# A change to a kernel

A Trainium2 kernel in raw Bass. Each change is traced through the code before it is run; then its result is given, and at the end why.

## The inputs

From the reference program:

~~~python
kernel_name = 'mk_conv_preact_d1_conv_nhwc384_r2_3da043'
_drawn_inputs = setup_inputs
def setup_inputs(seed: int=0):
    np.random.seed(seed)
    _w = jnp.asarray
    def _rec_inputs():
        import jax
        import jax.numpy as jnp
        _gk = jax.random.key(seed)
        x = 0.0001064 + 1 * jax.random.normal(jax.random.fold_in(_gk, 1), (2, 128, 128, 192), jnp.float32)
        return x
    x = _rec_inputs()
    def _L0_conv_setup():
        import jax, jax.numpy as jnp
        import numpy as np
        WINDOW = (1, 5, 20)
        FILL = 1.0
        def box_sum(x, axis, w):
            if w == 1:
                return x
            lo = w // 2
            hi = w - lo - 1
            xm = jnp.moveaxis(x, axis, -1)
            shp = xm.shape
            xr = xm.reshape(-1, 1, shp[-1])
            k = jnp.ones((1, 1, w), x.dtype)
            y = jax.lax.conv_general_dilated(xr, k, window_strides=(1,), padding=[(lo, hi)])
            return jnp.moveaxis(y.reshape(shp), -1, axis)
        key = jax.random.key(seed)
        x = jax.random.normal(key, (2, 128, 128, 192), dtype=jnp.float32)
        return {'x': x}
    _L0_conv_all = _L0_conv_setup()
    _L0_conv_in = {k: v for k, v in _L0_conv_all.items() if k in ()}
    del _L0_conv_all
    return {'x': x}
def setup_inputs(seed=0):
    import zlib
    import numpy as np
    out = dict(_drawn_inputs(seed))
    spreads = {}
    factors = {}
    for name, (base, spread) in spreads.items():
        noise = np.random.default_rng([zlib.crc32(name.encode()), seed]).standard_normal(out[name].shape)
        drawn = base * np.exp(spread * noise) if base else spread * noise
        out[name] = jnp.asarray(drawn.astype(out[name].dtype))
    for name, factor in factors.items():
        out[name] = (out[name] * factor).astype(out[name].dtype)
    return out
~~~

## The kernel

This version passes the check below. Parts that the changes do not touch are left out, as marked.

~~~python
from contextlib import ExitStack
import concourse.bass as bass
from concourse import mybir
F32 = mybir.dt.float32
ALU = mybir.AluOpType
ACT = mybir.ActivationFunctionType
AX = mybir.AxisListType
BATCH, ROWS, W, C = 2, 128, 128, 192
GROUPS = 32
GC = C // GROUPS
W_WIN, C_WIN = 5, 20
W_LO = W_WIN // 2
C_LO = C_WIN // 2
C_HI = C_WIN - C_LO - 1
EPS = 1e-5
TINY = 1e-26
PAIR = 2
PCOLS = PAIR * C
CHUNKS = PCOLS // 128
DUO = 2
DROWS = DUO * PAIR
DCOLS = DUO * PCOLS
STEP_DUOS = 2
STEP = STEP_DUOS * DROWS
STEPS = ROWS // STEP
DUOS = ROWS // DROWS
TOTAL = BATCH * DUOS
LAST = TOTAL - 1
SPAN = [(max(128 * j - C_HI, 0), min(128 * (j + 1) + C_LO, PCOLS)) for j in range(CHUNKS)]
SPAN_AT = [sum(b - a for a, b in SPAN[:j]) for j in range(CHUNKS + 1)]
SPANS = SPAN_AT[CHUNKS]
RAW = 15
RAW_DUOS = RAW * STEP_DUOS
FIRST_FILL = RAW_DUOS - 2
SLOTS = RAW + STEPS
HALF = STEPS // 2
XC2_SLOT, S2_SLOT, LATE_SLOTS = HALF, HALF + 2, 2
SUM_SLOT, MORE_SLOT = HALF + 4, RAW + HALF
RING_SLOT, RING_SLOTS = MORE_SLOT + 1, 3
FIRST_SUMMED = DUOS + 2
SUM_RING = 2
PITCH = C + C_LO
REACH = PITCH + C
BLOCKS = (REACH + C_WIN - 1) // C_WIN
LINE = BLOCKS * C_WIN
PADDED = PAIR * PITCH + C_WIN
LOADS = 8
LOAD_STEPS = STEPS // LOADS
LOAD_DUOS = LOAD_STEPS * STEP_DUOS
TAIL = 2
BOX_AHEAD = 2
SQUARE_AHEAD = 3
CENTRE_AHEAD = 4
SWAPPED = RAW_DUOS - BOX_AHEAD
XC_RINGS, RATIO_RINGS = (2, 3), (2, 3)
U_RING, Q_RING = 2, 2
LATE_RING = LATE_SLOTS * STEP_DUOS
EARLY_BLOCK = ROWS // LOADS
LATE_SETS = ((0, 2), (2, 4), (4, 8))
SET_AT = (0, 4, 2)
SET_FROM = (7, 11, 20)
SET_DUO, SET_LATE_DUO = (5, 5, 3), (5, 5, 6)
TRIPLES = (2 * LOADS, 2 * len(LATE_SETS))
WEIGHTS = (TRIPLES[0], 8)
COUNT = tuple(ROWS * GC // n for n in WEIGHTS)
JOIN_AT, MEAN_AT, VAR_AT = 29, 29, 30
EDGES = [(w, W_LO + 1 + min(w, W - 1 - w)) for w in (0, 1, W - 2, W - 1)]
COEFS = 1 + len(EDGES)
def window_ratio_kernel(nc, x, out):
    ctx = ExitStack()
    with ctx:
        sb = lambda name, shape: ctx.enter_context(nc.sbuf_tensor(name, shape, F32))
        ps = lambda name: ctx.enter_context(nc.psum_tensor(name, [128, DUO, 512], F32))
        sem = lambda name: ctx.enter_context(nc.semaphore(name))
# ... lines 75 to 93 left out
        def weighted(a):
            (rows, lanes), (group, groups), (step, _) = a.ap
            return bass.AP(a.tensor, a.offset, [[rows, lanes], [group, groups], [step, 2], [2 * step, 2], [2 * step, 2]])
# ... lines 97 to 100 left out
        S, U, D, N = ps("S"), ps("U"), ps("D"), ps("N")
# ... lines 102 to 128 left out
        dve_own = sem("dve_own")
# ... lines 130 to 133 left out
        dev_ready = sem("dev_ready")
        dev_squared = sem("dev_squared")
        mean_sum_ready = sem("mean_sum_ready")
        mean_in_psum = sem("mean_in_psum")
        late_mean_in_psum = sem("late_mean_in_psum")
        offsets_in_psum = sem("offsets_in_psum")
        ssq_ready = sem("ssq_ready")
        var_in_psum = sem("var_in_psum")
        mean_ready = sem("mean_ready")
        b20_ready = sem("b20_ready")
        inv_ready = sem("inv_ready")
        group_var_ready = sem("group_var_ready")
        root_ready = sem("root_ready")
        scale_ready = sem("scale_ready")
        scaled_ready = sem("scaled_ready")
        squares_ready = sem("squares_ready")
        scanned = sem("scanned")
        of_20_ready = sem("of_20_ready")
        added = [sem(f"added{i}") for i in range(RATIO_RINGS[1])]
        xc_ready = sem("xc_ready")
        xc2_ready = sem("xc2_ready")
        first_xc_ready = sem("first_xc_ready")
        first_xc2_ready = sem("first_xc2_ready")
        s_ready = sem("s_ready")
        u_ready = sem("u_ready")
        s2_ready = sem("s2_ready")
        us_ready = sem("us_ready")
# ... lines 161 to 166 left out
        ratio_ready = sem("ratio_ready")
        out_ready = sem("out_ready")
        tail_d_ready = sem("tail_d_ready")
        tail_r0_ready = sem("tail_r0_ready")
        tail_q_ready = sem("tail_q_ready")
        tail_n_ready = sem("tail_n_ready")
        tail_t_ready = sem("tail_t_ready")
        tail_ratio_ready = sem("tail_ratio_ready")
        tail_ready = [sem("tail_ready0"), sem("tail_ready1")]
        stored = [sem("stored0"), sem("stored1")]
        block = ctx.enter_context(nc.Block())
        def batch(n):
            return n // DUOS
        def is_raw(n):
            return n < RAW_DUOS
        def d_prev(n):
            return n - 2 if n <= SWAPPED else n - 1
        def d_bank(n):
            return S if n < SWAPPED and n % 2 or n == LAST else D
        def n_bank(n):
            return U if n == LAST else N
        def raw_bank(n):
            if n < FIRST_FILL:
                return (S, N)[n % 2]
            return (U, S)[n - FIRST_FILL]
        def raw_bank_free(n):
            return max([k + 1 for k in range(n) if raw_bank(k) is raw_bank(n)], default=0)
        def slot(n):
            t = n % DUOS // STEP_DUOS
            if batch(n) == 0:
                return RAW + t
            return t if t < HALF else RAW + t - HALF
        def summed(n):
            return FIRST_SUMMED <= n < TOTAL
        def nth_summed(n):
            return n - FIRST_SUMMED
        def accumulated(n):
            return DUOS <= n < TOTAL - STEP_DUOS
        def in_tail(n):
            return n >= TOTAL - TAIL
        def nth_pair(n, i):
            return (n - TOTAL + TAIL) * DUO + i + 1
        def own_pairs(n):
            return 1 if summed(n) else DUO
        def added_at(n):
            return 16 * ((n - DUOS) // RATIO_RINGS[1] + 1)
        def wait_added(eng, n):
            eng.wait_ge(added[(n - DUOS) % RATIO_RINGS[1]], added_at(n))
        def x_rows(n, duos=1):
            first = slot(n) * STEP + n % STEP_DUOS * DROWS
            return xs[:, first:first + duos * DROWS, :]
        def x_flat(n):
            return x_rows(n).rearrange("p r c -> p (r c)")
        def raw_box(n, duos=1):
            flat = xs[:, 0:RAW * STEP, :].rearrange("p r c -> p (r c)")
            return flat[:, n * DCOLS:(n + duos) * DCOLS]
        def late(first, n):
            return raw_box(first * STEP_DUOS + n % LATE_RING)
        def xc_of(n):
            if batch(n):
                return late_rings[:, n % XC_RINGS[1], :]
            return xc[:, n % XC_RINGS[0], :]
        def ratio_of(n):
            if batch(n):
                return late_rings[:, XC_RINGS[1] + n % RATIO_RINGS[1], :]
            return ratio[:, n % RATIO_RINGS[0], :]
        def ratio_prev(n):
            m = n - RATIO_RINGS[batch(n)]
            return m if m >= 0 and batch(m) == batch(n) else None
        def xc2_of(n):
            return xc_of(n) if is_raw(n) else late(XC2_SLOT, n)
        def s2_of(n):
            return raw_box(n) if is_raw(n) else late(S2_SLOT, n)
        def dram_rows(t, n, duos=1):
            b = batch(n)
            first = (n - b * DUOS) * DROWS
            return t[b, first:first + duos * DROWS, :, :].rearrange("h w c -> w h c")
        def pairs(a):
            return a.rearrange("p (a b) -> p a b", b=PCOLS)
        def in_bank(bank):
            return bank[:, :, 0:PCOLS]
        def wait_loaded1(eng, j):
            eng.wait_ge(loaded1[j], 16 * 2 * (LATE_SETS[j][1] - LATE_SETS[j][0]))
        @block.sync
        def _(sp):
            def load(n, duos, arrived):
                sp.dma_start(x_rows(n, duos), dram_rows(x, n, duos)).then_inc(arrived, 16)
            def load1(t):
                arrived = next(loaded1[j] for j, (a, b) in enumerate(LATE_SETS) if a <= t % HALF < b)
                load(DUOS + STEP_DUOS * t, STEP_DUOS, arrived)
            def store(t):
                n = STEP_DUOS * t
                if t >= 2:
                    sp.wait_ge(stored[t % 2], 16 * (t // 2))
                if accumulated(n):
                    later = n + STEP_DUOS - 1 + RATIO_RINGS[1]
                    if later >= TOTAL:
                        sp.wait_ge(tail_t_ready, 2 * nth_pair(later - 1, 0) - 1)
                        wait_added(sp, n + STEP_DUOS - 1)
                    elif in_tail(later):
                        sp.wait_ge(tail_t_ready, 2 * nth_pair(later, 0) - 1)
                    else:
                        sp.wait_ge(t1_ready, later + 1)
                else:
                    sp.wait_ge(out_ready, n + STEP_DUOS)
                sp.dma_start(dram_rows(out, n, STEP_DUOS), x_rows(n, STEP_DUOS)).then_inc(stored[t % 2], 16)
            load(0, STEP_DUOS, first_loaded)
            load(STEP_DUOS, LOAD_DUOS - STEP_DUOS, loaded0[0])
            for j in range(1, LOADS):
                load(j * LOAD_DUOS, LOAD_DUOS, loaded0[j])
            for t in range(STEPS):
                if t < HALF:
                    sp.wait_ge(n_ready, STEP_DUOS * (t + 1))
                    load1(t)
                if 0 < t <= HALF:
                    sp.wait_ge(stored[(t - 1) % 2], 16 * ((t - 1) // 2 + 1))
                    load1(HALF + t - 1)
                store(t)
            for t in range(STEPS, BATCH * STEPS - 1):
                store(t)
            sp.wait_ge(out_ready, DUOS + DUO)
            sp.dma_start(dram_rows(out, LAST - 1), x_rows(LAST - 1)).then_inc(stored[1], 16)
            for i in range(DUO):
                first = ROWS - DROWS + i * PAIR
                sp.wait_ge(tail_ready[i], 1)
                sp.dma_start(out[BATCH - 1, first:first + PAIR, :, :].rearrange("h w c -> w h c"),
                             x_rows(LAST)[:, i * PAIR:(i + 1) * PAIR, :]).then_inc(stored[0], 16)
            sp.wait_ge(stored[0], 16 * (BATCH * STEPS // 2 + DUO))
            sp.wait_ge(stored[1], 16 * (BATCH * STEPS // 2))
        @block.gpsimd
        def _(pool):
            own = [0]
            def band(ap, conditions):
                nc.gpsimd.memset(ap, 1.0).then_inc(pool_own, 1)
                own[0] += 1
                for base, channel, pattern in conditions:
                    pool.wait_ge(pool_own, own[0])
                    nc.gpsimd.affine_select(out=ap, in_=ap, compare_op=ALU.is_ge, fill=0.0, base=base,
                                            pattern=pattern, channel_multiplier=channel)\
                      .then_inc(pool_own, 1)
                    own[0] += 1
            def banded(j, r):
                first, end = SPAN[j]
                g0, g1 = max(first, r * C), min(end, (r + 1) * C)
                f0, f1 = max(128 * j, r * C) - 128 * j, min(128 * (j + 1), (r + 1) * C) - 128 * j
                if g0 >= g1 or f0 >= f1:
                    return
                at, cols = SPAN_AT[j] + g0 - first, g1 - g0
                inside = [(g0 - 128 * j + C_HI, -1, [[1, cols]]), (128 * j - g0 + C_LO, 1, [[-1, cols]])]
                row = [(-f0, 1, [[0, cols]])] * (f0 > 0) + [(f1 - 1, -1, [[0, cols]])] * (f1 < 128)
                band(b20[:, at:at + cols], inside + row)
            band(b5[:, :], [(W_LO, -1, [[1, W]]), (W_LO, 1, [[-1, W]])])
            pool.wait_ge(pool_own, own[0])
            nc.gpsimd.memset(averager[0][:, :], 1.0 / (TRIPLES[0] * 128)).then_inc(bands_ready, 1)
            for j in range(CHUNKS):
                for r in range(PAIR):
                    banded(j, r)
            pool.wait_ge(pool_own, own[0])
            nc.gpsimd.memset(averager[1][:, :], 1.0 / (WEIGHTS[1] * 128)).then_inc(bands_ready, 1)
            def centre(n):
                b = batch(n)
                m = n - XC_RINGS[b]
                if m < b * DUOS:
                    if n == DUOS:
                        for i in range(RING_SLOTS):
                            t = RING_SLOT + i - RAW
                            pool.wait_ge(stored[t % 2], 16 * (t // 2 + 1))
                elif is_raw(m):
                    pool.wait_ge(u_ready, m + 1)
                else:
                    pool.wait_ge(xc2_ready, m + 1)
                    pool.wait_ge(s_ready, m + 1 - RAW_DUOS)
                mean = mean_c[:, :, :].rearrange("p r c -> p (r c)").unsqueeze(1).to_broadcast([128, DUO, PCOLS])
                if n == DUOS:
                    for i in range(DUO):
                        nc.gpsimd.tensor_tensor(pairs(xc_of(n))[:, i, :], pairs(x_flat(n))[:, i, :], mean[:, i, :],
                                                ALU.subtract).then_inc((first_xc_ready, xc_ready)[i], 1)
                    return
                nc.gpsimd.tensor_tensor(pairs(xc_of(n)), pairs(x_flat(n)), mean, ALU.subtract)\
                  .then_inc(xc_ready, 1)
            def finish(n):
                if in_tail(n):
                    for i in range(DUO if n < LAST else 1):
                        pool.wait_ge(tail_ratio_ready, nth_pair(n, i))
                        nc.gpsimd.tensor_tensor(pairs(x_flat(n))[:, i, :], pairs(x_flat(n))[:, i, :],
                                                pairs(ratio_of(n))[:, i, :], ALU.add)\
                          .then_inc(out_ready if n < LAST else tail_ready[0], 1)
                    return
                pool.wait_ge(ratio_ready, n + 1)
                if accumulated(n):
                    pool.dma_start(x_flat(n), ratio_of(n), accum_op=ALU.add).then_inc(added[(n - DUOS) % RATIO_RINGS[1]], 16)
                    return
                nc.gpsimd.tensor_tensor(x_flat(n), x_flat(n), ratio_of(n), ALU.add)\
                  .then_inc(out_ready, 1)
            def normalise(n):
                k = nth_summed(n)
                if k >= SUM_RING:
                    pool.wait_ge(squares_ready, k - SUM_RING + 1)
                else:
                    pool.wait_ge(scale_ready, 1)
                pool.wait_ge(xc_ready, n + 1)
                pair = xc_of(n)[:, PCOLS:2 * PCOLS].rearrange("p (r c) -> p r c", r=PAIR)
                nc.gpsimd.tensor_tensor(rows_of(padded[k % SUM_RING][:, C_LO:PADDED]), pair,
                                        scale_c.rearrange("p (r c) -> p r c", r=PAIR), ALU.mult)\
                  .then_inc(scaled_ready, 1)
            def add_sums(n):
                k = nth_summed(n)
                pool.wait_ge(scanned, k + 1)
                if k >= SUM_RING:
                    pool.wait_ge(d_ready, n - SUM_RING + 1)
                nc.gpsimd.tensor_tensor(of_20[k % SUM_RING].rearrange("p (r c) -> p r c", r=PAIR), rows_of(heads[k % SUM_RING]),
                                        rows_of(ends[k % SUM_RING]), ALU.add).then_inc(of_20_ready, 1)
            def clear_sums():
                pool.wait_ge(n_ready, (SUM_SLOT + 2) * STEP_DUOS)
                nc.gpsimd.memset(sums[:, 0:SUM_RING * PADDED], 0.0).then_inc(pool_own, 1)
                nc.gpsimd.memset(restart, 1.0).then_inc(pool_own, 1)
                pool.wait_ge(pool_own, own[0] + 2)
                nc.gpsimd.memset(restart.rearrange("p (a b) -> p a b", b=C_WIN)[:, :, 0], 0.0).then_inc(bands_ready, 1)
            pool.wait_ge(first_loaded, 16)
# ... lines 386 to 390 left out
            for n in range(TOTAL):
# ... lines 392 to 402 left out
                if summed(n + BOX_AHEAD):
                    add_sums(n + BOX_AHEAD)
                if m != DUOS:
                    finish(n)
                if m == FIRST_SUMMED:
                    normalise(m)
        @block.scalar
        def _(act):
            def keep_raw(n):
                act.wait_ge(raw_in_psum, n + 1)
                nc.scalar.activation(pairs(raw_box(n)), in_bank(raw_bank(n)), ACT.Copy).then_inc(raw_kept, 1)
            def square_xc(n):
                if n == DUOS:
                    act.wait_ge(first_xc_ready, 1)
                    act.wait_ge(u_ready, n - LATE_RING + 1)
                    nc.scalar.activation(pairs(xc2_of(n))[:, 0, :], pairs(xc_of(n))[:, 0, :], ACT.Square)\
                      .then_inc(first_xc2_ready, 1)
                    act.wait_ge(xc_ready, n + 1)
                    nc.scalar.activation(pairs(xc2_of(n))[:, 1, :], pairs(xc_of(n))[:, 1, :], ACT.Square)\
                      .then_inc(xc2_ready, 1)
                    return
                act.wait_ge(xc_ready, n + 1)
                if n == RAW_DUOS:
                    act.wait_ge(n_ready, (XC2_SLOT + LATE_SLOTS) * STEP_DUOS)
                if not is_raw(n) and not is_raw(n - LATE_RING):
                    act.wait_ge(u_ready, n - LATE_RING + 1)
                own = own_pairs(n) * PCOLS
                nc.scalar.activation(xc2_of(n)[:, 0:own], xc_of(n)[:, 0:own], ACT.Square).then_inc(xc2_ready, 1)
            def square_line(n):
                k = nth_summed(n)
                act.wait_ge(scaled_ready, k + 1)
                act.wait_ge(us_ready, n)
                if k:
                    act.wait_ge(scanned, k)
                nc.scalar.activation(squares_ps, padded[k % SUM_RING], ACT.Square).then_inc(squares_ready, 1)
            def keep_u(n):
                act.wait_ge(u_ready, n + 1)
                if n >= U_RING:
                    act.wait_ge(d_ready, n - U_RING + 1)
                own = own_pairs(n)
                nc.scalar.activation(pairs(u[:, n % U_RING, :])[:, 0:own, :], in_bank(U)[:, 0:own, :], ACT.Copy)\
                  .then_inc(us_ready, 1)
            def square_s(n):
                if n == RAW_DUOS:
                    act.wait_ge(n_ready, (S2_SLOT + LATE_SLOTS) * STEP_DUOS)
                if not is_raw(n - LATE_RING):
                    act.wait_ge(n_ready, n - LATE_RING + 1)
                act.wait_ge(s_ready, n - RAW_DUOS + 1)
                nc.scalar.activation(pairs(s2_of(n)), in_bank(S), ACT.Square).then_inc(s2_ready, 1)
            def square_raw(t):
                n = STEP_DUOS * t
                act.wait_ge(edges_ready, 1 + (t > 0))
                boxes = pairs(raw_box(n, STEP_DUOS))
                for j in range(CHUNKS):
                    chunk = slice(128 * j, 128 * (j + 1))
                    ins = nc.scalar.activation(boxes[:, :, chunk], boxes[:, :, chunk], ACT.Square,
                                               bias=offsets[:, j, 0:1])
                ins.then_inc(s2_ready, STEP_DUOS)
            def square_box(n):
                if n >= TOTAL:
                    return
                if not is_raw(n):
                    square_s(n)
                elif n % STEP_DUOS == 0:
                    square_raw(n // STEP_DUOS)
            def take_root(n):
                act.wait_ge(d_ready, n + 1)
                if n >= Q_RING:
                    act.wait_ge(t2_ready, n - Q_RING + 1)
                nc.scalar.activation(pairs(q[:, n % Q_RING, :]), in_bank(d_bank(n)), ACT.Abs_reciprocal_sqrt, bias=-TINY)\
                  .then_inc(r0_ready, 1)
            def square_root(n):
                act.wait_ge(r0_ready, n + 1)
                nc.scalar.activation(q[:, n % Q_RING, :], q[:, n % Q_RING, :], ACT.Square).then_inc(q_ready, 1)
            def roots_by_pairs(n):
                act.wait_ge(t2_ready, n - Q_RING + 1)
                for i in range(DUO):
                    if i == 0:
                        act.wait_ge(tail_d_ready, n - TOTAL + TAIL + 1)
                    else:
                        act.wait_ge(d_ready, n + 1)
                    of_pair = pairs(q[:, n % Q_RING, :])[:, i, :]
                    nc.scalar.activation(of_pair, d_bank(n)[:, i, 0:PCOLS], ACT.Abs_reciprocal_sqrt, bias=-TINY)\
                      .then_inc(tail_r0_ready, 1)
                    act.wait_ge(tail_r0_ready, nth_pair(n, i))
                    nc.scalar.activation(of_pair, of_pair, ACT.Square).then_inc(tail_q_ready, 1)
            act.wait_ge(b5d_ready, 1)
            nc.scalar.activation(q[:, 0, 0:1], c1_row[:, 0:1], ACT.Abs_reciprocal_sqrt)
            for n in range(FIRST_FILL + 1):
                keep_raw(n)
            act.wait_ge(dev_ready, 1)
            nc.scalar.activation(dev[0], dev[0], ACT.Square).then_inc(dev_squared, 1)
            square_xc(0)
            keep_raw(FIRST_FILL + 1)
            square_xc(1)
            keep_u(0)
            act.wait_ge(inv_ready, 1)
            for j in range(CHUNKS):
                cols = slice(SPAN_AT[j], SPAN_AT[j + 1])
                ins = nc.scalar.activation(b20_r[0][:, cols], b20[:, cols], ACT.Copy, scale=inv_var[:, j:j + 1])
            ins.then_inc(b20_ready, 1)
            square_xc(2)
            square_raw(0)
            for n in range(TOTAL):
                if in_tail(n):
# ... lines 508 to 511 left out
                if n + BOX_AHEAD < TOTAL:
                    keep_u(n + BOX_AHEAD)
                if n + SQUARE_AHEAD < TOTAL:
                    square_xc(n + SQUARE_AHEAD)
                if summed(n + SQUARE_AHEAD):
                    square_line(n + SQUARE_AHEAD)
                square_box(n + BOX_AHEAD)
                if n == VAR_AT:
                    act.wait_ge(group_var_ready, 1)
                    nc.scalar.activation(root_ps, dev_sum[:, :], ACT.Abs_reciprocal_sqrt)
                    nc.scalar.activation(mean_sum[:, :], dev_sum[:, :], ACT.Abs_reciprocal_sqrt).then_inc(root_ready, 1)
        @block.tensor
        def _(pe):
            def box5(bank, rows, weights, own=DUO, wait_second=None):
                for i in range(own):
                    if i and wait_second:
                        wait_second()
                    for j in range(CHUNKS):
                        chunk, at = slice(128 * j, 128 * (j + 1)), i * PCOLS + 128 * j
                        mm = nc.tensor.matmul(bank[:, i, chunk], rows[:, at:at + 128], weights[:, :],
                                              start=True, stop=True)
                return mm
            def box20(bank, data, b, own=DUO, pair_ready=None):
                for i in range(own):
                    for j, (first, end) in enumerate(SPAN):
                        at = i * PCOLS + 128 * j
                        mm = nc.tensor.matmul(bank[:, i, first:end], data[:, at:at + 128],
                                              b20_r[b][:, SPAN_AT[j]:SPAN_AT[j + 1]], start=j == 0,
                                              stop=j == CHUNKS - 1, skip_group_check=True)
                    if pair_ready and i == 0:
                        mm.then_inc(pair_ready, 1)
                return mm
            def box_raw(n):
                if n == 0:
                    pe.wait_ge(first_loaded, 16)
                elif n == STEP_DUOS or n % LOAD_DUOS == 0:
                    pe.wait_ge(loaded0[n // LOAD_DUOS], 16)
                if raw_bank_free(n):
                    pe.wait_ge(raw_kept, raw_bank_free(n))
                box5(raw_bank(n), x_flat(n), b5).then_inc(raw_in_psum, 1)
            def box_s(n):
                pe.wait_ge(xc_ready, n + 1)
                if is_raw(n - 1):
                    pe.wait_ge(t1_ready, SWAPPED)
                else:
                    pe.wait_ge(s2_ready, n)
                if n == VAR_AT + BOX_AHEAD + 1:
                    pe.wait_ge(scale_ready, 1)
                box5(S, xc_of(n), b5).then_inc(s_ready, 1)
            def box_u(n):
                if n == DUOS:
                    pe.wait_ge(first_xc2_ready, 1)
                else:
                    pe.wait_ge(xc2_ready, n + 1)
                if n:
                    pe.wait_ge(us_ready, n)
                else:
                    pe.wait_ge(raw_kept, FIRST_FILL + 1)
                if n == MEAN_AT + BOX_AHEAD + 1:
                    pe.wait_ge(ssq_ready, 2)
                second = (lambda: pe.wait_ge(xc2_ready, n + 1)) if n == DUOS else None
                box5(U, xc2_of(n), b5d, own_pairs(n), second).then_inc(u_ready, 1)
            def sum_d(n):
                pe.wait_ge(us_ready, n + 1)
                if n == LAST:
                    pe.wait_ge(s2_ready, n + 1)
                elif d_prev(n) >= 0:
                    pe.wait_ge(t1_ready, d_prev(n) + 1)
                if n == 1:
                    pe.wait_ge(raw_kept, RAW_DUOS)
                mm = box20(d_bank(n), u[:, n % U_RING, :], batch(n), own_pairs(n), tail_d_ready if in_tail(n) else None)
                if summed(n):
                    k = nth_summed(n)
                    pe.wait_ge(of_20_ready, k + 1)
                    mm = nc.tensor.matmul(d_bank(n)[:, 1, 0:PCOLS], b5d[:, :], of_20[k % SUM_RING], start=True, stop=True)
                mm.then_inc(d_ready, 1)
            def sum_n(n):
                pe.wait_ge(s2_ready, n + 1)
                if n == LAST:
                    pe.wait_ge(us_ready, n + 1)
                elif n:
                    pe.wait_ge(ratio_ready, n)
                else:
                    pe.wait_ge(edges_ready, 2)
                if n == VAR_AT:
                    average_squares(1)
                box20(n_bank(n), s2_of(n), batch(n), DUO, tail_n_ready if in_tail(n) else None).then_inc(n_ready, 1)
            def average_block(j):
                pe.wait_ge(block_measured, j + 1)
                return nc.tensor.matmul(means_ps, averager[0][:, :], triples[0][:, :, 2 * j:2 * j + 2, :],
                                        start=j == 0, stop=j == LOADS - 1)
            def average_late_means():
                pe.wait_ge(us_ready, MEAN_AT + BOX_AHEAD + 1)
                pe.wait_ge(mean_sum_ready, 1)
                return nc.tensor.matmul(mean_ps[1], averager[1][:, :], mean_sum[:, :], start=True, stop=True)
            def average_squares(b):
                pe.wait_ge(ssq_ready, b + 1)
                flat = ssq_c[:, :, :].rearrange("p r c -> p (r c)")
                for j in range(CHUNKS):
                    out, cols = (var_ps[1][:, j:j + 1], 1) if b else (var_wide_ps[:, j, :], 128)
                    mm = nc.tensor.matmul(out, flat[:, 128 * j:128 * (j + 1)], averager[0][:, 0:cols],
                                          start=True, stop=True)
                if b:
                    by_group = ssq_c[:, 0, :].rearrange("p (g c) -> p g c", g=GROUPS)
                    mm = nc.tensor.matmul(group_var_ps, averager[0][:, :], by_group[:, :, 0], start=True, stop=True)
                return mm
            def spread_offsets():
                flat = mean_c[:, :, :].rearrange("p r c -> p (r c)")
                for j in range(CHUNKS):
                    mm = nc.tensor.matmul(offsets_wide_ps[:, j, :], flat[0:1, 128 * j:128 * (j + 1)], coefs,
                                          start=True, stop=True)
                return mm
# ... lines 624 to 641 left out
            for n in range(TOTAL):
                if n == 0 or n == DUOS:
                    pe.wait_ge(b20_ready, batch(n) + 1)
                sum_d(n)
                if n + BOX_AHEAD < TOTAL:
# ... lines 647 to 653 left out
        def _(dve):
            own = [0]
            def link(ins):
                own[0] += 1
                ins.then_inc(dve_own, 1)
                dve.wait_ge(dve_own, own[0])
            def measure(b, j, g):
                of_group = slice(g * GC, (g + 1) * GC)
                if b:
                    halves = xs[:, 0:2 * RAW * STEP, :].rearrange("p (a r) c -> p a r c", a=2)
                    a, end = LATE_SETS[j]
                    rows = halves[:, :, STEP * a:STEP * end, of_group]
                    to = triples[b][:, g, SET_AT[j]:SET_AT[j] + 2, :]
                    return nc.vector.bn_stats(to.rearrange("p a b -> p (a b)"), rows)
                first = RAW * STEP + EARLY_BLOCK * j
                rows = xs[:, first:first + EARLY_BLOCK, of_group]
                to = triples[b][:, g:g + 1, 2 * j:2 * j + 2, :]
                return nc.vector.bn_stats(to.rearrange("p g a b -> p (g a b)"), rows)
            def sum_m2(b):
                nc.vector.tensor_reduce(m2_sum[b], triples[b][:, :, :, 2], AX.X, ALU.add)
            def spread_mean(b):
                mean_g = mean_ps[b].unsqueeze(2)
                for r in range(PAIR):
                    ins = nc.vector.tensor_copy(mean_c[:, r, :].rearrange("p (g c) -> p g c", g=GROUPS),
                                                mean_g.to_broadcast([128, GROUPS, GC]))
                ins.then_inc(mean_ready, 1)
            def deviate(b, to):
                return nc.vector.tensor_tensor(to, triples[b][:, :, :, 1],
                                               mean_ps[b].unsqueeze(2).to_broadcast([128, GROUPS, TRIPLES[b]]),
                                               ALU.subtract)
            def spread_late():
                dve.wait_ge(late_mean_in_psum, 1)
                dve.wait_ge(xc_ready, DUOS)
                spread_mean(1)
                deviate(1, late_dev[:, :, :])
                link(deviate(1, dev[1]))
                squares = nc.vector.tensor_tensor(late_dev[:, :, :], late_dev[:, :, :], dev[1], ALU.mult)
                sum_m2(1)
                own[0] += 1
                squares.then_inc(dve_own, 1)
                dve.wait_ge(dve_own, own[0])
                sum_squares(1, late_dev[:, :, :])
            def sum_squares(b, squares):
                by_channel = lambda a: a.unsqueeze(2).to_broadcast([128, GROUPS, GC])
                if b:
                    link(nc.vector.tensor_reduce(dev_sum[:, :], weighted(squares), AX.XYZ, ALU.add))
                else:
                    link(nc.vector.tensor_reduce(dev_sum[:, :], squares, AX.X, ALU.add))
                for r in range(PAIR):
                    ins = nc.vector.scalar_tensor_tensor(ssq_c[:, r, :].rearrange("p (g c) -> p g c", g=GROUPS),
                                                         by_channel(dev_sum[:, :]), float(COUNT[b]),
                                                         by_channel(m2_sum[b]), ALU.mult, ALU.add)
                ins.then_inc(ssq_ready, 1)
            def fold_variance(b):
                link(nc.vector.tensor_scalar(inv_var[:, :], var_ps[b], 1.0 / COUNT[0], EPS, ALU.mult, ALU.add))
                return nc.vector.reciprocal(inv_var[:, :], inv_var[:, :])
            def scale_late_bands():
                link(fold_variance(1))
                for j in range(CHUNKS):
                    cols = slice(SPAN_AT[j], SPAN_AT[j + 1])
                    ins = nc.vector.tensor_scalar(b20[:, cols], b20[:, cols], inv_var[:, j:j + 1], None, ALU.mult)
                ins.then_inc(b20_ready, 1)
                fold_group_variance()
            def fold_group_variance():
                link(nc.vector.tensor_scalar(group_var_ps, group_var_ps, 1.0 / COUNT[0], EPS, ALU.mult, ALU.add))
                nc.vector.tensor_copy(dev_sum[:, :], group_var_ps).then_inc(group_var_ready, 1)
            def spread_scale():
                root = mean_sum[:, :]
                dve.wait_ge(root_ready, 1)
                link(nc.vector.tensor_tensor(newton_ps, root_ps, dev_sum[:, :], ALU.mult))
                link(nc.vector.tensor_tensor(newton_ps, newton_ps, root, ALU.mult))
                link(nc.vector.tensor_scalar(newton_ps, newton_ps, -0.5, 1.5, ALU.mult, ALU.add))
                link(nc.vector.tensor_tensor(root, newton_ps, root, ALU.mult))
                dve.wait_ge(stored[0], 16 * (HALF // 2 + 1))
                for r in range(PAIR):
                    ins = nc.vector.tensor_copy(scale_c[:, r * C:(r + 1) * C].rearrange("p (g c) -> p g c", g=GROUPS),
                                                root.unsqueeze(2).to_broadcast([128, GROUPS, GC]))
                ins.then_inc(scale_ready, 1)
            def sum_windows(n):
                k = nth_summed(n)
                dve.wait_ge(squares_ready, k + 1)
                if k == 0:
                    dve.wait_ge(bands_ready, 3)
                if k >= SUM_RING:
                    dve.wait_ge(of_20_ready, k - SUM_RING + 1)
                end, head = ends[k % SUM_RING], heads[k % SUM_RING]
                nc.vector.tensor_tensor_scan(end[:, 0:LINE][:, ::-1], restart, squares_ps[:, 0:LINE][:, ::-1], 0.0,
                                             ALU.mult, ALU.add)
                nc.vector.tensor_tensor_scan(head[:, 0:REACH], squares_ps[:, C_WIN - 1:C_WIN - 1 + REACH],
                                             restart[:, 0:REACH], 0.0, ALU.add, ALU.mult).then_inc(scanned, 1)
            def keep_offsets():
                link(nc.vector.tensor_copy(offsets[:, :, :], offsets_ps))
            def mend_edges(n, duos):
                boxes = raw_box(n, duos).rearrange("p (n j w) -> p n j w", j=CHUNKS, w=128)
                half = len(EDGES) // 2
                for first, w in ((1, 0), (1 + half, W - half)):
                    edge = boxes[:, :, :, w:w + half]
                    add = offsets_ps[:, :, first:first + half].unsqueeze(1).to_broadcast([128, duos * DUO, CHUNKS, half])
                    ins = nc.vector.tensor_tensor(edge, edge, add, ALU.add)
                ins.then_inc(edges_ready, 1)
            def wait_kept(n):
                if accumulated(n):
                    wait_added(dve, n)
                else:
                    dve.wait_ge(out_ready, n + 1)
            def quotient(n, behind_t1=None, before_ratio=None):
                if summed(n + 2):
                    sum_windows(n + 2)
                dve.wait_ge(q_ready, n + 1)
                if ratio_prev(n) is not None:
                    wait_kept(ratio_prev(n))
                t1 = pairs(ratio_of(n))
                nc.vector.scalar_tensor_tensor(t1, in_bank(d_bank(n)), -TINY, pairs(q[:, n % Q_RING, :]),
                                               ALU.add, ALU.mult).then_inc(t1_ready, 1)
                if behind_t1:
                    behind_t1()
                dve.wait_ge(n_ready, n + 1)
                nc.vector.scalar_tensor_tensor(in_bank(N), in_bank(N), TINY, pairs(q[:, n % Q_RING, :]),
                                               ALU.add, ALU.mult).then_inc(t2_ready, 1)
                if before_ratio:
                    before_ratio()
                dve.wait_ge(t1_ready, n + 1)
                dve.wait_ge(t2_ready, n + 1)
                nc.vector.scalar_tensor_tensor(t1, t1, 2.0, in_bank(N), ALU.add, ALU.mult).then_inc(ratio_ready, 1)
            def quotient_by_pairs(n):
                q_of, t1, t2 = pairs(q[:, n % Q_RING, :]), pairs(ratio_of(n)), in_bank(n_bank(n))
                rows = pairs(x_flat(n))
                wait_kept(ratio_prev(n))
                for i in range(DUO):
                    dve.wait_ge(tail_q_ready, nth_pair(n, i))
                    nc.vector.scalar_tensor_tensor(t1[:, i, :], d_bank(n)[:, i, 0:PCOLS], -TINY, q_of[:, i, :],
                                                   ALU.add, ALU.mult).then_inc(tail_t_ready, 1)
                    if i == 0:
                        dve.wait_ge(tail_n_ready, n - TOTAL + TAIL + 1)
                    else:
                        dve.wait_ge(n_ready, n + 1)
                    nc.vector.scalar_tensor_tensor(t2[:, i, :], t2[:, i, :], TINY, q_of[:, i, :], ALU.add, ALU.mult)\
                      .then_inc(tail_t_ready, 1)
                for i in range(DUO):
                    dve.wait_ge(tail_t_ready, 2 * nth_pair(n, i))
                    to = t1 if n < LAST or i == 0 else t2
                    nc.vector.scalar_tensor_tensor(to[:, i, :], t1[:, i, :], 2.0, t2[:, i, :], ALU.add, ALU.mult)\
                      .then_inc(tail_ratio_ready, 1)
                if n == LAST:
                    dve.wait_ge(tail_ratio_ready, nth_pair(LAST, 1))
                    nc.vector.tensor_tensor(rows[:, 1, :], rows[:, 1, :], t2[:, 1, :], ALU.add).then_inc(tail_ready[1], 1)
            link(nc.vector.memset(c1_row[:, :], float(W_WIN)))
            for w, c1 in EDGES:
# ... lines 802 to 812 left out
            for j in range(LOADS):
                dve.wait_ge(loaded0[j], 16)
                for g in range(GROUPS):
                    ins = measure(0, j, g)
                ins.then_inc(block_measured, 1)
            dve.wait_ge(block_measured, LOADS)
            dve.wait_ge(mean_in_psum, 1)
            dve.wait_ge(raw_kept, FIRST_FILL)
            link(nc.vector.tensor_reduce(mean_ps[0], means_ps[:, :, :, 1], AX.X, ALU.add))
            spread_mean(0)
            deviate(0, dev[0]).then_inc(dev_ready, 1)
            sum_m2(0)
            dve.wait_ge(dev_squared, 1)
            sum_squares(0, dev[0])
            dve.wait_ge(offsets_in_psum, 1)
            keep_offsets()
            dve.wait_ge(bands_ready, 2)
            dve.wait_ge(var_in_psum, 1)
            fold_variance(0).then_inc(inv_ready, 1)
            mend_edges(0, STEP_DUOS)
            dve.wait_ge(u_ready, 2)
            nc.vector.tensor_copy(pairs(u[:, 1, :]), in_bank(U)).then_inc(us_ready, 1)
            dve.wait_ge(raw_kept, RAW_DUOS)
            mend_edges(STEP_DUOS, RAW_DUOS - STEP_DUOS)
            unmeasured = [(j, g) for j in range(len(LATE_SETS)) for g in range(GROUPS)]
            for n in range(TOTAL - TAIL):
                if n == JOIN_AT:
                    for j, g in unmeasured:
                        ins = measure(1, j, g)
                    unmeasured = []
                    link(ins)
                    nc.vector.tensor_reduce(mean_sum[:, :], weighted(triples[1][:, :, :, 1]), AX.XYZ, ALU.add)\
                      .then_inc(mean_sum_ready, 1)
                quotient(n, behind_t1=spread_late if n == MEAN_AT else None,
                         before_ratio=scale_late_bands if n == VAR_AT else None)
                if n == VAR_AT:
                    spread_scale()
                for j in range(len(LATE_SETS)):
                    if n == SET_FROM[j]:
                        wait_loaded1(dve, j)
                arrived = [(j, g) for j, g in unmeasured if n >= SET_FROM[j]]
                if arrived:
                    j = arrived[0][0]
                    for j, g in arrived[:(SET_DUO if n < SWAPPED else SET_LATE_DUO)[j]]:
                        ins = measure(1, j, g)
                        unmeasured.remove((j, g))
            for n in range(TOTAL - TAIL, TOTAL):
                quotient_by_pairs(n)
def kernel(x):
    import numpy as np
    import concourse.bacc as bacc
    from concourse.bass_utils import run_bass_kernel_spmd
    nc = bacc.Bacc("TRN2", target_bir_lowering=False, num_devices=1, dynamic_dma_scratch_size=1024)
    x = np.ascontiguousarray(x)
    x_dram = nc.dram_tensor("x", x.shape, F32, kind="ExternalInput").ap()
    out_dram = nc.dram_tensor("out", x.shape, F32, kind="ExternalOutput").ap()
    window_ratio_kernel(nc, x_dram, out_dram)
    r = run_bass_kernel_spmd(nc, [{"x": x}], core_ids=[0])
    return r.results[0]["out"]
~~~

## The check

Each version is built for the chip and then run in the instruction-level simulator with its race detector on. The run must end, and the outputs must be finite and agree with the reference within bounds. A version can fail by a data race, a semaphore race, a deadlock, NaN or inf, wrong values, a read of memory that it has not written, or a refusal by the build. The simulator fills memory that was never written with NaN and refuses most reads of bytes that still belong to an earlier tile.

## Change 1, to the kernel above

~~~diff
--- before.py
+++ after.py
@@ -59,7 +59,7 @@
 LATE_SETS = ((0, 2), (2, 4), (4, 8))
 SET_AT = (0, 4, 2)
 SET_FROM = (7, 11, 20)
-SET_DUO, SET_LATE_DUO = (5, 5, 3), (5, 5, 6)
+SET_DUO, SET_MORE, SET_LATE_DUO = (5, 5, 3), 4, (5, 5, 6)
 TRIPLES = (2 * LOADS, 2 * len(LATE_SETS))
 WEIGHTS = (TRIPLES[0], 8)
 COUNT = tuple(ROWS * GC // n for n in WEIGHTS)
@@ -140,6 +140,7 @@
         ssq_ready = sem("ssq_ready")
         var_in_psum = sem("var_in_psum")
         mean_ready = sem("mean_ready")
+        dev_used = sem("dev_used")
         b20_ready = sem("b20_ready")
         inv_ready = sem("inv_ready")
         group_var_ready = sem("group_var_ready")
@@ -173,6 +174,7 @@
         tail_t_ready = sem("tail_t_ready")
         tail_ratio_ready = sem("tail_ratio_ready")
         tail_ready = [sem("tail_ready0"), sem("tail_ready1")]
+        last_stored = sem("last_stored")
         stored = [sem("stored0"), sem("stored1")]
         block = ctx.enter_context(nc.Block())
         def batch(n):
@@ -247,6 +249,11 @@
             return bank[:, :, 0:PCOLS]
         def wait_loaded1(eng, j):
             eng.wait_ge(loaded1[j], 16 * 2 * (LATE_SETS[j][1] - LATE_SETS[j][0]))
+        def store_last_pair(eng, i, done):
+            first = ROWS - DROWS + i * PAIR
+            eng.wait_ge(tail_ready[i], 1)
+            eng.dma_start(out[BATCH - 1, first:first + PAIR, :, :].rearrange("h w c -> w h c"),
+                          x_rows(LAST)[:, i * PAIR:(i + 1) * PAIR, :]).then_inc(done, 16)
         @block.sync
         def _(sp):
             def load(n, duos, arrived):
@@ -286,12 +293,9 @@
                 store(t)
             sp.wait_ge(out_ready, DUOS + DUO)
             sp.dma_start(dram_rows(out, LAST - 1), x_rows(LAST - 1)).then_inc(stored[1], 16)
-            for i in range(DUO):
-                first = ROWS - DROWS + i * PAIR
-                sp.wait_ge(tail_ready[i], 1)
-                sp.dma_start(out[BATCH - 1, first:first + PAIR, :, :].rearrange("h w c -> w h c"),
-                             x_rows(LAST)[:, i * PAIR:(i + 1) * PAIR, :]).then_inc(stored[0], 16)
-            sp.wait_ge(stored[0], 16 * (BATCH * STEPS // 2 + DUO))
+            store_last_pair(sp, 0, stored[0])
+            sp.wait_ge(stored[0], 16 * (BATCH * STEPS // 2 + 1))
+            sp.wait_ge(last_stored, 16)
             sp.wait_ge(stored[1], 16 * (BATCH * STEPS // 2))
         @block.gpsimd
         def _(pool):
@@ -337,7 +341,7 @@
                     pool.wait_ge(xc2_ready, m + 1)
                     pool.wait_ge(s_ready, m + 1 - RAW_DUOS)
                 mean = mean_c[:, :, :].rearrange("p r c -> p (r c)").unsqueeze(1).to_broadcast([128, DUO, PCOLS])
-                if n == DUOS:
+                if n % DUOS == 0:
                     for i in range(DUO):
                         nc.gpsimd.tensor_tensor(pairs(xc_of(n))[:, i, :], pairs(x_flat(n))[:, i, :], mean[:, i, :],
                                                 ALU.subtract).then_inc((first_xc_ready, xc_ready)[i], 1)
@@ -412,9 +416,10 @@
                 act.wait_ge(raw_in_psum, n + 1)
                 nc.scalar.activation(pairs(raw_box(n)), in_bank(raw_bank(n)), ACT.Copy).then_inc(raw_kept, 1)
             def square_xc(n):
-                if n == DUOS:
-                    act.wait_ge(first_xc_ready, 1)
-                    act.wait_ge(u_ready, n - LATE_RING + 1)
+                if n % DUOS == 0:
+                    act.wait_ge(first_xc_ready, batch(n) + 1)
+                    if n:
+                        act.wait_ge(u_ready, n - LATE_RING + 1)
                     nc.scalar.activation(pairs(xc2_of(n))[:, 0, :], pairs(xc_of(n))[:, 0, :], ACT.Square)\
                       .then_inc(first_xc2_ready, 1)
                     act.wait_ge(xc_ready, n + 1)
@@ -495,7 +500,6 @@
             square_xc(0)
             keep_raw(FIRST_FILL + 1)
             square_xc(1)
-            keep_u(0)
             act.wait_ge(inv_ready, 1)
             for j in range(CHUNKS):
                 cols = slice(SPAN_AT[j], SPAN_AT[j + 1])
@@ -520,6 +524,7 @@
                     act.wait_ge(group_var_ready, 1)
                     nc.scalar.activation(root_ps, dev_sum[:, :], ACT.Abs_reciprocal_sqrt)
                     nc.scalar.activation(mean_sum[:, :], dev_sum[:, :], ACT.Abs_reciprocal_sqrt).then_inc(root_ready, 1)
+            store_last_pair(act, 1, last_stored)
         @block.tensor
         def _(pe):
             def box5(bank, rows, weights, own=DUO, wait_second=None):
@@ -559,8 +564,8 @@
                     pe.wait_ge(scale_ready, 1)
                 box5(S, xc_of(n), b5).then_inc(s_ready, 1)
             def box_u(n):
-                if n == DUOS:
-                    pe.wait_ge(first_xc2_ready, 1)
+                if n % DUOS == 0:
+                    pe.wait_ge(first_xc2_ready, batch(n) + 1)
                 else:
                     pe.wait_ge(xc2_ready, n + 1)
                 if n:
@@ -568,8 +573,8 @@
                 else:
                     pe.wait_ge(raw_kept, FIRST_FILL + 1)
                 if n == MEAN_AT + BOX_AHEAD + 1:
-                    pe.wait_ge(ssq_ready, 2)
-                second = (lambda: pe.wait_ge(xc2_ready, n + 1)) if n == DUOS else None
+                    pe.wait_ge(dev_used, 1)
+                second = (lambda: pe.wait_ge(xc2_ready, n + 1)) if n % DUOS == 0 else None
                 box5(U, xc2_of(n), b5d, own_pairs(n), second).then_inc(u_ready, 1)
             def sum_d(n):
                 pe.wait_ge(us_ready, n + 1)
@@ -688,10 +693,9 @@
                 deviate(1, late_dev[:, :, :])
                 link(deviate(1, dev[1]))
                 squares = nc.vector.tensor_tensor(late_dev[:, :, :], late_dev[:, :, :], dev[1], ALU.mult)
+                squares.then_inc(dev_used, 1)
                 sum_m2(1)
-                own[0] += 1
-                squares.then_inc(dve_own, 1)
-                dve.wait_ge(dve_own, own[0])
+                dve.wait_ge(dev_used, 1)
                 sum_squares(1, late_dev[:, :, :])
             def sum_squares(b, squares):
                 by_channel = lambda a: a.unsqueeze(2).to_broadcast([128, GROUPS, GC])
@@ -743,6 +747,9 @@
                                              restart[:, 0:REACH], 0.0, ALU.add, ALU.mult).then_inc(scanned, 1)
             def keep_offsets():
                 link(nc.vector.tensor_copy(offsets[:, :, :], offsets_ps))
+            def keep_first_u(n):
+                dve.wait_ge(u_ready, n + 1)
+                nc.vector.tensor_copy(pairs(u[:, n, :]), in_bank(U)).then_inc(us_ready, 1)
             def mend_edges(n, duos):
                 boxes = raw_box(n, duos).rearrange("p (n j w) -> p n j w", j=CHUNKS, w=128)
                 half = len(EDGES) // 2
@@ -756,7 +763,7 @@
                     wait_added(dve, n)
                 else:
                     dve.wait_ge(out_ready, n + 1)
-            def quotient(n, behind_t1=None, before_ratio=None):
+            def quotient(n, arrived, behind_t1=None, before_ratio=None):
                 if summed(n + 2):
                     sum_windows(n + 2)
                 dve.wait_ge(q_ready, n + 1)
@@ -772,9 +779,13 @@
                                                ALU.add, ALU.mult).then_inc(t2_ready, 1)
                 if before_ratio:
                     before_ratio()
+                for j, g in arrived[:1]:
+                    measure(1, j, g)
                 dve.wait_ge(t1_ready, n + 1)
                 dve.wait_ge(t2_ready, n + 1)
                 nc.vector.scalar_tensor_tensor(t1, t1, 2.0, in_bank(N), ALU.add, ALU.mult).then_inc(ratio_ready, 1)
+                for j, g in arrived[1:]:
+                    measure(1, j, g)
             def quotient_by_pairs(n):
                 q_of, t1, t2 = pairs(q[:, n % Q_RING, :]), pairs(ratio_of(n)), in_bank(n_bank(n))
                 rows = pairs(x_flat(n))
@@ -826,12 +837,12 @@
             sum_squares(0, dev[0])
             dve.wait_ge(offsets_in_psum, 1)
             keep_offsets()
+            keep_first_u(0)
             dve.wait_ge(bands_ready, 2)
             dve.wait_ge(var_in_psum, 1)
             fold_variance(0).then_inc(inv_ready, 1)
             mend_edges(0, STEP_DUOS)
-            dve.wait_ge(u_ready, 2)
-            nc.vector.tensor_copy(pairs(u[:, 1, :]), in_bank(U)).then_inc(us_ready, 1)
+            keep_first_u(1)
             dve.wait_ge(raw_kept, RAW_DUOS)
             mend_edges(STEP_DUOS, RAW_DUOS - STEP_DUOS)
             unmeasured = [(j, g) for j in range(len(LATE_SETS)) for g in range(GROUPS)]
@@ -843,19 +854,19 @@
                     link(ins)
                     nc.vector.tensor_reduce(mean_sum[:, :], weighted(triples[1][:, :, :, 1]), AX.XYZ, ALU.add)\
                       .then_inc(mean_sum_ready, 1)
-                quotient(n, behind_t1=spread_late if n == MEAN_AT else None,
-                         before_ratio=scale_late_bands if n == VAR_AT else None)
-                if n == VAR_AT:
-                    spread_scale()
                 for j in range(len(LATE_SETS)):
                     if n == SET_FROM[j]:
                         wait_loaded1(dve, j)
                 arrived = [(j, g) for j, g in unmeasured if n >= SET_FROM[j]]
                 if arrived:
                     j = arrived[0][0]
-                    for j, g in arrived[:(SET_DUO if n < SWAPPED else SET_LATE_DUO)[j]]:
-                        ins = measure(1, j, g)
-                        unmeasured.remove((j, g))
+                    more = j < 2 and n % SET_MORE == 0
+                    arrived = arrived[:(SET_DUO if n < SWAPPED else SET_LATE_DUO)[j] + more]
+                    unmeasured = unmeasured[len(arrived):]
+                quotient(n, arrived, behind_t1=spread_late if n == MEAN_AT else None,
+                         before_ratio=scale_late_bands if n == VAR_AT else None)
+                if n == VAR_AT:
+                    spread_scale()
             for n in range(TOTAL - TAIL, TOTAL):
                 quotient_by_pairs(n)
 def kernel(x):
~~~

### Trace

1. Hunks in order.
- `SET_MORE = 4` is added.
- Semaphores `dev_used` and `last_stored` are added.
- `store_last_pair` is factored out. SP stores pair 0 on `stored[0]`; ACT stores pair 1 on `last_stored`.
- `centre`, `square_xc` and `box_u` now split n=0 as well as n=32 (`first_xc_ready`, `first_xc2_ready`).
- ACT loses `keep_u(0)`, and DVE gains `keep_first_u(0)` (bank U, `u[:,0,:]`, `us_ready`).
- `box_u(32)` waits `dev_used` 1 instead of `ssq_ready` 2. The squares instruction increments `dev_used` instead of `dve_own`.
- `wait_loaded1` moves ahead of `quotient(n)`. Measures run inside `quotient`, one before the ratio and the rest after it.

2. Final stores. DUOS=32, STEPS=16, TOTAL=64. `store(t)` runs t=0..30, so `stored[0]` gets 16 even stores, 256. Pair 0 brings it to 272, and the wait is 16*(16+1)=272. `stored[1]` gets 15 odd stores plus LAST-1, which is 256, the value waited. `last_stored` gets one DMA, 16. ACT waits `tail_ready[1]` 1, incremented by the DVE add that writes `rows[:, 1, :]`. Pool's `finish(LAST)` touches pair 0 only. The ACT queue is HWDGE, and a plain fp32 copy is legal there. ACT issues it after its last loop trip, so nothing on ACT waits behind it. Each full increment is awaited.

3. Split of duo 0: do the counts still match n+1? Pool n=0: pair 0 makes `first_xc_ready` 1, pair 1 makes `xc_ready` 1. Duos 1..31 raise `xc_ready` to 32. n=32 gives `first_xc_ready` 2 and `xc_ready` 33. ACT waits `batch(n) + 1`, so 1 then 2, and raises `first_xc2_ready` to 1 then 2; `box_u` waits the same values. `xc2_ready` still gains one per duo. `dve.wait_ge(xc_ready, DUOS)` in `spread_late` still means that duos 0..31 are centred.

4. Does the split of duo 0 race in place? `xc2_of(0)` is `xc_of(0)`. ACT squares pair 0 while Pool may write pair 1, in disjoint columns. ACT waits `xc_ready` 1 before pair 1. PE reads pair 0 after `first_xc2_ready` 1, and the lambda waits `xc2_ready` 1 before pair 1. The ring slot is rewritten by `centre(2)`, after `pool.wait_ge(u_ready, m + 1)` with m=0, hence after both halves. Bank U was last read by `keep_raw(28)`; PE waits `raw_kept` 29. The skipped `u_ready` wait for n=0 would only have guarded a late ring that duo 0 does not use.

5. `keep_first_u(0)`. DVE waits `u_ready` 1, copies U to `u[:,0,:]` and raises `us_ready` to 1. `box_u(1)` waits that before rewriting U. `keep_first_u(1)` makes it 2. The first ACT increment is `keep_u(2)`, waiting `u_ready` 3, and `box_u(2)` itself waits `us_ready` 2. The two engines' increments are thus ordered. Reuse of u slot 0 by `keep_u(2)` waits `d_ready` 1. A VectorE PSUM read to SBUF in fp32 is legal.

6. Could this block? `inv_ready` now sits behind `u_ready` 1. `box_u(0)` needs `square_xc(0)` and `raw_kept` 29; on ACT both precede the `inv_ready` wait. `square_xc(0)` needs `dev_ready`, raised earlier by DVE. DVE has also raised `ssq_ready` 1 and passed `offsets_in_psum`, so `average_squares(0)` on either side of `box_u(0)` has its input. The startup order on PE (lines 624 to 641) is left out. The printed PE waits tied to later DVE work are `b20_ready` and `edges_ready`, both used from the main loop. No cycle shows.

7. ACT without `keep_u(0)`: did its `u_ready` 1 wait protect something later? `square_xc(2)` waits `xc_ready` 3, and `centre(2)` waited `u_ready` 1. The writes to `b20_r[0]` are unrelated to U. Nothing printed loses its order.

8. `dev_used`. On DVE: `spread_mean(1)`, both deviates (the second linked), squares with `dev_used`, `sum_m2(1)`, wait `dev_used` 1, reduce. The reduce needs only the squares result, covered. `m2_sum[1]` is read after the `link` on the reduce, a later instruction of the FIFO engine than `sum_m2`. `own` is no longer advanced there, and `dve_own` gets no increment there, so the counts agree.

9. What does `box_u(32)` lose by not waiting `ssq_ready` 2? The reads of `mean_ps[1]` and `dev[1]` end no later than the squares instruction. After it come `sum_m2(1)`, the reduce over `late_dev` into `dev_sum`, and `ssq_c`. A hazard would need `m2_sum[1]` or one of these in bank U. Their placement is in left-out lines, so no fault can be shown; this stays the main doubt. `average_squares(1)` waits `ssq_ready` 2 by itself. The new mean in `mean_c` reaches `box_u(32)` through Pool and ACT, not through this wait.

10. Earlier `wait_loaded1`: deadlock? At n=7, set 0 needs loads t=0,1,8,9. The last, `load1(9)`, sits in SP trip 2: `n_ready` 6 and store(1), with `out_ready` 4. DVE has finished quotients 0..6, so `ratio_ready` is 7. `sum_n(5)` needs `ratio_ready` 5, and `finish(3)` needs 4. At n=11, `load1(11)` needs `n_ready` 10 and store(3), `out_ready` 8; DVE has done 0..10. At n=20, `load1(15)` needs store(7), `out_ready` 16; DVE has done 0..19. None needs the quotient now behind the wait.

11. Measurement counts. Set 0: n=7:5, 8:6, 9..11:15, 12:6, total 32. Set 1: n=13..15:15, 16:6, 17,18:10, 19:1, total 32. Set 2: n=20..27 gives 24, n=28 gives 6, leaving 2. At n=29 the join measures 2, so `link(ins)` takes a fresh instruction. `unmeasured` is ordered by j and SET_FROM rises, so `arrived` is its prefix and `unmeasured[len(arrived):]` removes exactly those measured. `arrived` is defined on every trip; for n=29 onward it is empty.

12. Placement inside `quotient`. `measure(1, j, g)` reads xs slots 0..7 and 15..22 after `wait_loaded1`, and writes `triples[1]`. The ratio still waits both `t1_ready` and `t2_ready`. Batch-1 rows are altered only by `finish(32)` and later, long after the join. The join's `link` follows all earlier FIFO measures, so `weighted(triples[1]...)` reads complete data. Each measure's output is its own two triples, written once.

13. Weighing. Counts, ring reuse, semaphore targets and the moved load waits all close. The riskiest access is `box_u(32)` overwriting bank U; `squares.then_inc(dev_used, 1)` with `pe.wait_ge(dev_used, 1)` closes it for `dev[1]` and `mean_ps[1]`. Only an unseen placement of `m2_sum[1]` in U would turn it into a race. The forecast is a pass.

Verdict before the run: it passes the check (chance of passing: 84 in 100).

### Result

The version passed the check.

## Why change 1 passed

A near version failed with a semaphore race:

~~~text
SemaphoreRace: Activation (I-1738) increments semaphore 166:stored0 from 272 to 288 and is not ordered after SP (I-134)'s wait for it >= 112, which can be met by SP (I-129) (incremented it to 112) and also by this update: on hardware the wait may pass after either.
~~~

From that version to this one:

~~~diff
--- before.py
+++ after.py
@@ -175,4 +175,5 @@
         tail_ratio_ready = sem("tail_ratio_ready")
         tail_ready = [sem("tail_ready0"), sem("tail_ready1")]
+        last_stored = sem("last_stored")
         stored = [sem("stored0"), sem("stored1")]
         block = ctx.enter_context(nc.Block())
@@ -249,9 +250,9 @@
         def wait_loaded1(eng, j):
             eng.wait_ge(loaded1[j], 16 * 2 * (LATE_SETS[j][1] - LATE_SETS[j][0]))
-        def store_last_pair(eng, i):
+        def store_last_pair(eng, i, done):
             first = ROWS - DROWS + i * PAIR
             eng.wait_ge(tail_ready[i], 1)
             eng.dma_start(out[BATCH - 1, first:first + PAIR, :, :].rearrange("h w c -> w h c"),
-                          x_rows(LAST)[:, i * PAIR:(i + 1) * PAIR, :]).then_inc(stored[0], 16)
+                          x_rows(LAST)[:, i * PAIR:(i + 1) * PAIR, :]).then_inc(done, 16)
         @block.sync
         def _(sp):
@@ -293,6 +294,7 @@
             sp.wait_ge(out_ready, DUOS + DUO)
             sp.dma_start(dram_rows(out, LAST - 1), x_rows(LAST - 1)).then_inc(stored[1], 16)
-            store_last_pair(sp, 0)
-            sp.wait_ge(stored[0], 16 * (BATCH * STEPS // 2 + DUO))
+            store_last_pair(sp, 0, stored[0])
+            sp.wait_ge(stored[0], 16 * (BATCH * STEPS // 2 + 1))
+            sp.wait_ge(last_stored, 16)
             sp.wait_ge(stored[1], 16 * (BATCH * STEPS // 2))
         @block.gpsimd
@@ -523,5 +525,5 @@
                     nc.scalar.activation(root_ps, dev_sum[:, :], ACT.Abs_reciprocal_sqrt)
                     nc.scalar.activation(mean_sum[:, :], dev_sum[:, :], ACT.Abs_reciprocal_sqrt).then_inc(root_ready, 1)
-            store_last_pair(act, 1)
+            store_last_pair(act, 1, last_stored)
         @block.tensor
         def _(pe):
~~~

The easiest place to break was the move of the final pair-1 store from SP to ACT. In the near version both pair stores incremented `stored[0]`. The message names ACT's increment "from 272 to 288" as not ordered after SP's wait for 112. That value matches `sp.wait_ge(stored[t % 2], 16 * (t // 2))` at t=14, normally met by store 12. ACT waits for `tail_ready[1]`, and no printed line makes that follow SP's wait or the increments that the wait counted. The rule behind the message: an increment that could also meet a wait must be ordered after it, or after the increments that the wait counted.

Here `store_last_pair(act, 1, last_stored)` gives ACT's DMA its own semaphore, whose only wait is `sp.wait_ge(last_stored, 16)`. Every increment of `stored[0]` then belongs to a DMA that SP issues, after SP's earlier waits. Sixteen even-numbered stores give 256 and pair 0 gives 272, the value awaited. Before the change SP issued both pair stores, so program order gave the same protection.

The DMA page also warns that two DMAs in flight on one semaphore can fill each other's counts; `last_stored` keeps the ACT store out of that. The other edits close too: `us_ready`, the split duo 0, `dev_used`, and measurement counts of 32, 32 and 24+6+2.

The trace in hindsight. The forecast was right. Step 2 decided it for the store: it counted 256, 272 and 16 correctly, but did not ask whether an ACT increment of `stored[0]` would be ordered with SP's earlier waits, which is what `last_stored` prevents.

Step 6 is false in "The printed PE waits tied to later DVE work are `b20_ready` and `edges_ready`". `us_ready` belongs there: `box_u(1)` waits for it at 1, now raised by `keep_first_u(0)`. That copy needs only `u_ready` 1, so the conclusion stands.

Steps 6 and 9 rested on left-out lines: PE's startup order and the placement of `m2_sum[1]`. The pass settles both doubts for the simulator; on a chip they are not run.

To carry over. When a DMA that increments a shared semaphore moves to another issuing engine, check for every earlier wait on that semaphore that the wait, or the increments it counted, come before the moved increment, beyond the final total; a semaphore of its own removes the question.
